# Gated cross-attention and sign-weight feed-forward layer with layer norms

A Trainium2 kernel in raw Bass, and a series of changes to it. Each change is traced through the code, then its result is given.

The kernel takes 32 tiles of 128 rows, eight to a batch, through a layer norm, attention over 64 context keys, a gated residual, a second layer norm and a feed-forward product with the signs of the weights. The sync queue loads inputs and weights, stores results, and refills `kt_cur` and `kd_cur` with the keys of a batch. The tensor engine does transposes and matmuls into PSUM; the scalar engine makes the high halves of most fp16 splits, the exponentials and the weight signs; the vector engine does statistics, low halves and residual additions; gpsimd computes the reciprocal standard deviations, adds the bias and stores the keys to DRAM scratch. Tiles 0 and 1 run in a prologue and in 32 paired blocks that also prepare the remaining weights, tiles 2 and 3 enter their attention there, and seven loop passes of four steps follow. Every order between engines and transfers comes from counting semaphores, with thresholds that are constants or are computed from an index such as the tile's.

## The inputs

The reference program's inputs, by name, type and shape:

~~~text
x: float32 [4, 1024, 2048]
ctx_4096: float32 [4, 64, 2048]
g_xattn: float32 [1]
g_ffn: float32 [1]
L0_ffn_weight_real: float32 [2048, 2048]
L0_ffn_bias: float32 [2048]
~~~

## The kernel

This version passes the check below.

~~~python
import concourse.bass as bass
from concourse import mybir
from contextlib import ExitStack
P = 128
BANK = 512
GROUP = BANK // P
LN_SCALE = 2.0 ** 10
PROB_SCALE = 2.0 ** 14
KEY_TOP = 2.0 ** 14
EPS = 1e-5
def flamingo_gated_kernel(
    nc: bass.Bass,
    x: bass.AP,
    ctx_keys: bass.AP,
    g_xattn: bass.AP,
    g_ffn: bass.AP,
    weight: bass.AP,
    bias: bass.AP,
    out: bass.AP,
):
    F32, F16, I32 = mybir.dt.float32, mybir.dt.float16, mybir.dt.int32
    ALU = mybir.AluOpType
    ACT = mybir.ActivationFunctionType
    X = mybir.AxisListType.X
    NB, S, D = x.shape
    NKEY = ctx_keys.shape[1]
    DO = weight.shape[0]
    NT = NB * S // P
    ND = D // P
    NC = D // BANK
    NG = ND // GROUP
    NW = DO // P
    TILES_PER_BATCH = S // P
    RX, RW = 4, 3
    STEPS = 4
    LOOPS = (NT - 4) // STEPS
    BLOCKS = 16
    assert NKEY * 2 == P and D == DO and NC == 4 and NG == 4 and NB == 4
    assert TILES_PER_BATCH == 2 * STEPS and NT == 4 + STEPS * LOOPS
    x_t = x.rearrange("b (t p) d -> (b t) p d", p=P)
    out_t = out.rearrange("b (t p) d -> (b t) p d", p=P)
    ctx_t = ctx_keys.rearrange("(i b) k d -> i (b k) d", b=2)
    w_t = weight.rearrange("(t p) d -> t p d", p=P)
    X1T_AT = {0: [0, 1], 1: [2], 2: [3]}
    XT_AT = {4: 0, 5: 1, 6: 2, 7: 3}
    SCORES_AT, PT_AT = 8, 10
    C_AT = {11: 0, 12: 1, 13: 2, 14: 3}
    PAIR_XT = {4: (2, 0), 5: (2, 1), 6: (2, 2), 7: (2, 3), 16: (3, 0), 17: (3, 1), 18: (3, 2), 19: (3, 3)}
    PAIR_SCORES = {8: 2, 20: 3}
    PAIR_PT = {10: 2, 22: 3}
    PAIR_C = {11: (2, 0), 12: (2, 1), 13: (2, 2), 14: (2, 3), 23: (3, 0), 24: (3, 1), 25: (3, 2), 26: (3, 3)}
    PAIR_X1T = {28: [0, 1], 29: [2], 30: [3]}
    PAIR_ALPHA = {7: 1, 15: 2, 23: 3}
    PAIR_BLOCKS = 32
    def seq_xT(u):
        return {0: 0, 1: 12, 2: 24, 3: 28}[u] if isinstance(u, int) and u < 4 else u * 8 + 8
    def seq_x1T(u):
        return {0: 16, 1: 20, 2: 32}[u] if isinstance(u, int) and u < 3 else u * 8 + 12
    SEQ_KEYS = 4
    def seq_y(t, n):
        return 2 * n + t if isinstance(t, int) and t < 2 else t * 4 + n
    with ExitStack() as ctx:
        def sb(name, shape, dt=F32):
            return ctx.enter_context(nc.sbuf_tensor(name, shape, dt))
        def psum(name, shape):
            return ctx.enter_context(nc.psum_tensor(name, shape, F32))
        def sem(name):
            return ctx.enter_context(nc.semaphore(name))
        kt_dram = nc.dram_tensor("kt_dram", [NB, P, ND * P], F16, kind="Internal").ap()
        kd_dram = nc.dram_tensor("kd_dram", [NB, P, 2 * D], F16, kind="Internal").ap()
        wsign = sb("wsign", [P, ND, DO], F16)
        alpha_b = sb("alpha_b", [P, DO])
        bias_b = sb("bias_b", [P, DO])
        kt_cur = sb("kt_cur", [P, ND, P], F16)
        kd_cur = sb("kd_cur", [P, 2, D], F16)
        xr = sb("xr", [P, RX, D])
        x1t = sb("x1t", [P, 2, 2, D], F16)
        qt = sb("qt", [P, 2, D], F16)
        xn1 = sb("xn1", [P, D])
        xn2 = sb("xn2", [P, D])
        ytmp = sb("ytmp", [P, 2, BANK])
        wstage = sb("wstage", [P, RW, D])
        kts = sb("kts", [P, 2, ND, P], F16)
        khl = x1t
        ident = sb("ident", [P, P])
        ident16 = sb("ident16", [P, P], F16)
        ones = sb("ones", [P, P])
        alpha_in = sb("alpha_in", [P, GROUP, P])
        abs_sum = sb("abs_sum", [P, NW])
        logits = sb("logits", [P, NKEY])
        ex = sb("ex", [P, NKEY])
        prob = sb("prob", [P, 2, NKEY], F16)
        pt = sb("pt", [P, P], F16)
        st1 = sb("st1", [P, NC, 6])
        st2 = sb("st2", [P, NC, 6])
        mv1 = sb("mv1", [P, 2])
        mv2 = sb("mv2", [P, 2])
        ve1 = sb("ve1", [P, 1])
        ve2 = sb("ve2", [P, 1])
        r1 = sb("r1", [P, 1])
        r2 = sb("r2", [P, 1])
        neg_half = sb("neg_half", [P, 1])
        eps = sb("eps", [P, 1])
        row_max = sb("row_max", [P, 1])
        neg_max = sb("neg_max", [P, 1])
        sum_ex = sb("sum_ex", [P, 1])
        rec_ex = sb("rec_ex", [P, 1])
        coef = sb("coef", [P, 1])
        kmax2 = sb("kmax2", [P, 2])
        kmax = sb("kmax", [P, 1])
        kmax_all = sb("kmax_all", [P, 1])
        kpow = sb("kpow", [P, 1])
        kinv = sb("kinv", [P, 1])
        kscale = sb("kscale", [P, 1])
        lscale = sb("lscale", [P, 1])
        neg_lscale = sb("neg_lscale", [P, 1])
        gates = sb("gates", [P, 2])
        tanh_g = sb("tanh_g", [P, 2])
        gx = sb("gx", [P, 1])
        gy = sb("gy", [P, 1])
        y_ps = psum("y_ps", [P, 2, BANK])
        tr_ps = psum("tr_ps", [P, 2, BANK])
        c_ps = psum("c_ps", [P, 2, BANK])
        s_ps = psum("s_ps", [P, BANK])
        w_ps = psum("w_ps", [P, BANK])
        pt_ps = s_ps[:, 2 * P:2 * P + P // 2].bitcast(F16)
        consts_in = sem("consts_in")
        bias_in = sem("bias_in")
        ctx_in = [sem(f"ctx_in{i}") for i in range(2)]
        x_in = [sem(f"x_in{s}") for s in range(RX)]
        out_done = [sem(f"out_done{s}") for s in range(RX)]
        w_in = [sem(f"w_in{s}") for s in range(RW)]
        kts_stored = sem("kts_stored")
        khl_stored = sem("khl_stored")
        kt_in = sem("kt_in")
        kd_in = sem("kd_in")
        ones_set = sem("ones_set")
        ident_zero = sem("ident_zero")
        ident_set = sem("ident_set")
        ident16_set = sem("ident16_set")
        half_set = sem("half_set")
        kmax2_set = sem("kmax2_set")
        kmax_set = sem("kmax_set")
        kmax_all_set = sem("kmax_all_set")
        kchain = sem("kchain")
        tanh_set = sem("tanh_set")
        gchain = sem("gchain")
        khl_high = sem("khl_high")
        khl_low = sem("khl_low")
        k_high = sem("k_high")
        w_tr = sem("w_tr")
        w_signed = sem("w_signed")
        w_abs = sem("w_abs")
        alpha_in_set = sem("alpha_in_set")
        alpha_tr = sem("alpha_tr")
        alpha_set = sem("alpha_set")
        stats1 = sem("stats1")
        mv1_set = sem("mv1_set")
        ve1_set = sem("ve1_set")
        r1_set = sem("r1_set")
        xn1_set = sem("xn1_set")
        tr_full = sem("tr_full")
        tr_free = sem("tr_free")
        q_high = sem("q_high")
        scores_ready = sem("scores_ready")
        logits_set = sem("logits_set")
        max_set = sem("max_set")
        neg_max_set = sem("neg_max_set")
        ex_set = sem("ex_set")
        rec_set = sem("rec_set")
        coef_set = sem("coef_set")
        prob_high = sem("prob_high")
        prob_set = sem("prob_set")
        pt_full = sem("pt_full")
        pt_set = sem("pt_set")
        c_ready = sem("c_ready")
        x1_set = sem("x1_set")
        stats2 = sem("stats2")
        mv2_set = sem("mv2_set")
        ve2_set = sem("ve2_set")
        r2_set = sem("r2_set")
        xn2_set = sem("xn2_set")
        x1b_set = sem("x1b_set")
        x1_high = sem("x1_high")
        y_ready = sem("y_ready")
        y_scaled = sem("y_scaled")
        y_added = sem("y_added")
        def chunk(n):
            return slice(n * BANK, (n + 1) * BANK)
        block = ctx.enter_context(nc.Block())
        @block.sync
        def _(sp):
            sp.dma_start(gates[:, 0:1], g_xattn.partition_broadcast(P)).then_inc(consts_in, 16)
            sp.dma_start(gates[:, 1:2], g_ffn.partition_broadcast(P)).then_inc(consts_in, 16)
            sp.dma_start(xr[:, 0, :], x_t[0]).then_inc(x_in[0], 16)
            for i in range(2):
                sp.dma_start(xr[:, 2 + i, :], ctx_t[i]).then_inc(ctx_in[i], 16)
            def load_w(w):
                if w >= RW:
                    sp.wait_ge(w_tr, NG * (w - RW + 1))
                    sp.wait_ge(w_abs, w - RW + 1)
                sp.dma_start(wstage[:, w % RW, :], w_t[w]).then_inc(w_in[w % RW], 16)
            def load_kt(batch):
                sp.dma_start(kt_cur[:, :, :].rearrange("p a b -> p (a b)"), kt_dram[batch]).then_inc(kt_in, 16)
            def load_kd(batch):
                sp.dma_start(kd_cur[:, :, :].rearrange("p a b -> p (a b)"), kd_dram[batch]).then_inc(kd_in, 16)
            load_w(0)
            sp.dma_start(xr[:, 1, :], x_t[1]).then_inc(x_in[1], 16)
            sp.dma_start(bias_b[:, :], bias.partition_broadcast(P)).then_inc(bias_in, 16)
            load_w(1)
            load_w(2)
            sp.wait_ge(kts_stored, 32)
            load_kt(0)
            sp.wait_ge(khl_stored, 16 * 8)
            load_kd(0)
            for i in range(2):
                load_w(3 + i)
                sp.wait_ge(tr_full, SEQ_KEYS + NG * (i + 1))
                sp.wait_ge(khl_low, i + 1)
                sp.dma_start(xr[:, 2 + i, :], x_t[2 + i]).then_inc(x_in[2 + i], 16)
            for w in range(5, NW):
                load_w(w)
            def store(u, r):
                sp.wait_ge(y_added, 7 if isinstance(u, int) and u == 0 else u * NC + NC)
                sp.dma_start(out_t[u], xr[:, r, :]).then_inc(out_done[r], 16)
            def reload(u, r, times):
                sp.wait_ge(out_done[r], times * 16)
                sp.dma_start(xr[:, r, :], x_t[u + RX]).then_inc(x_in[r], 16)
            store(0, 0)
            reload(0, 0, 1)
            with sp.Fori(0, LOOPS - 1) as i:
                for j in range(STEPS):
                    u, r = i * STEPS + (1 + j), (1 + j) % RX
                    store(u, r)
                    reload(u, r, i + (1 if j < 3 else 2))
                batch = (i + 2) // 2
                sp.wait_ge(scores_ready, i * STEPS + 2 * STEPS)
                load_kt(batch)
                sp.wait_ge(c_ready, i * STEPS * NC + 2 * STEPS * NC)
                load_kd(batch)
            for u in range(NT - RX - 3, NT - RX):
                store(u, u % RX)
                reload(u, u % RX, u // RX + 1)
            for r in range(RX):
                store(NT - RX + r, r)
            for r in range(RX):
                sp.wait_ge(out_done[r], 16 * (NT // RX))
        @block.gpsimd
        def _(pool):
            nc.gpsimd.memset(ident[:, :], 0.0).then_inc(ident_zero, 1)
            pool.wait_ge(ident_zero, 1)
            nc.gpsimd.affine_select(out=ident[:, :], in_=ident[:, :], compare_op=ALU.not_equal, fill=1.0, base=0,
                                    pattern=[[-1, P]], channel_multiplier=1).then_inc(ident_set, 1)
            nc.gpsimd.memset(neg_half[:, :], -0.5).then_inc(half_set, 1)
            nc.gpsimd.memset(eps[:, :], EPS).then_inc(half_set, 1)
            pool.wait_ge(half_set, 2)
            def rstd(u, mv, ve, r, mv_set, ve_set, r_set):
                pool.wait_ge(mv_set, u + 1)
                nc.gpsimd.tensor_tensor(ve[:, :], mv[:, 1:2], eps[:, :], ALU.add).then_inc(ve_set, 1)
                pool.wait_ge(ve_set, u + 1)
                nc.gpsimd.tensor_tensor(r[:, :], ve[:, :], neg_half[:, :], ALU.pow).then_inc(r_set, 1)
            def rstd1(u):
                rstd(u, mv1, ve1, r1, mv1_set, ve1_set, r1_set)
            def rstd2(u):
                rstd(u, mv2, ve2, r2, mv2_set, ve2_set, r2_set)
            def add_bias(u, r):
                pool.wait_ge(xn2_set, u + 1)
                nc.gpsimd.tensor_tensor(xr[:, r, :], xr[:, r, :], bias_b[:, :], ALU.add).then_inc(x1b_set, 1)
            pool.wait_ge(kmax_set, 1)
            nc.gpsimd.partition_all_reduce(kmax_all[:, :], kmax[:, :], P, bass.bass_isa.ReduceOp.max).then_inc(kmax_all_set, 1)
            rstd1(0)
            for i in range(2):
                pool.wait_ge(khl_low, i + 1)
                for b in range(2):
                    for c in range(2):
                        pool.dma_start(kd_dram[2 * i + b, NKEY * c:NKEY * (c + 1), :],
                                       khl[NKEY * b:NKEY * (b + 1), i, :, :].rearrange("p a b -> p (a b)")).then_inc(khl_stored, 16)
                pool.wait_ge(tr_free, SEQ_KEYS + NG * (i + 1))
                pool.dma_start(kt_dram[2 * i:2 * i + 2].rearrange("b p n -> p b n"),
                               kts[:, :, :, :].rearrange("p b a k -> p b (a k)")).then_inc(kts_stored, 16)
            rstd1(1)
            pool.wait_ge(gchain, 3)
            for u in range(2):
                rstd2(u)
                add_bias(u, u)
            for u in range(2, 4):
                rstd1(u)
                rstd2(u)
                add_bias(u, u)
            with pool.Fori(0, LOOPS) as i:
                for j in range(STEPS):
                    u = i * STEPS + (STEPS + j)
                    rstd1(u)
                    rstd2(u)
                    add_bias(u, j)
        @block.scalar
        def _(act):
            def high_group(dst, g, seq, done):
                act.wait_ge(tr_full, seq + g + 1)
                nc.scalar.activation(dst[:, chunk(g)], tr_ps[:, g % 2, :], ACT.Copy, scale=LN_SCALE).then_inc(done, 1)
            def high_x(u, g):
                if g == 0 and not (isinstance(u, int) and u == 0):
                    act.wait_ge(scores_ready, u)
                high_group(qt[:, 0, :], g, seq_xT(u), q_high)
            def high_x1(u, g, slot):
                if g == 0:
                    if not isinstance(u, int) or u >= 4:
                        act.wait_ge(y_ready, u * NC - NC)
                    elif u >= 2:
                        act.wait_ge(y_ready, 7 + u - 2)
                high_group(x1t[:, slot, 0, :], g, seq_x1T(u), x1_high)
            def exp(u):
                act.wait_ge(neg_max_set, u + 1)
                nc.scalar.activation(ex[:, :], logits[:, :], ACT.Exp, bias=neg_max[:, :], scale=lscale[:, :],
                                     accum_out=sum_ex[:, :]).then_inc(ex_set, 1)
            def copy_pt(u):
                act.wait_ge(pt_full, u + 1)
                nc.scalar.copy(pt[:, :], pt_ps).then_inc(pt_set, 1)
            def sign_group(m):
                w, g = m // NG, m % NG
                act.wait_ge(w_tr, m + 1)
                src = y_ps[:, m % 2, :] if m < 16 else w_ps[:, :]
                nc.scalar.activation(wsign[:, GROUP * g:GROUP * (g + 1), P * w:P * (w + 1)],
                                     src.rearrange("p (a b) -> p a b", a=GROUP), ACT.Sign).then_inc(w_signed, 1)
            def key_high(i, g):
                act.wait_ge(tr_full, SEQ_KEYS + NG * i + g + 1)
                if i == 1 and g == 0:
                    act.wait_ge(kts_stored, 16)
                src = tr_ps[:, g % 2, :].rearrange("p (a b k) -> p b a k", a=GROUP, b=2)
                for b in range(2):
                    last = nc.scalar.activation(kts[:, b, GROUP * g:GROUP * (g + 1), 0:NKEY], src[:, b], ACT.Copy,
                                                scale=kscale[:, :])
                last.then_inc(k_high, 1)
            act.wait_ge(consts_in, 32)
            nc.scalar.activation(tanh_g[:, :], gates[:, :], ACT.Tanh).then_inc(tanh_set, 1)
            for g in range(NG):
                high_x(0, g)
            act.wait_ge(kchain, 4)
            for i in range(2):
                act.wait_ge(ctx_in[i], 16)
                nc.scalar.activation(khl[:, i, 0, :], xr[:, 2 + i, :], ACT.Copy, scale=kscale[:, :]).then_inc(khl_high, 1)
                for g in range(NG):
                    key_high(i, g)
            for m in range(8):
                sign_group(m)
            exp(0)
            for g in range(NG):
                high_x(1, g)
            for m in range(8, 12):
                sign_group(m)
            copy_pt(0)
            exp(1)
            for m in range(12, 16):
                sign_group(m)
            act.wait_ge(c_ready, NC)
            copy_pt(1)
            for g in range(NG):
                high_x1(0, g, 0)
            for g in range(NG):
                high_x1(1, g, 1)
            for k in range(PAIR_BLOCKS):
                if k < 24:
                    sign_group(16 + 2 * k)
                    sign_group(17 + 2 * k)
                if k in PAIR_XT:
                    high_x(*PAIR_XT[k])
                if k in PAIR_SCORES:
                    exp(PAIR_SCORES[k])
                if k in PAIR_PT:
                    act.wait_ge(c_ready, NC * PAIR_PT[k])
                    copy_pt(PAIR_PT[k])
                for g in PAIR_X1T.get(k, []):
                    high_x1(2, g, 0)
            def step(t, r, attention=True):
                for g in range(NG):
                    high_x1(t + 1, g, (r + 1) % 2)
                if attention:
                    for g in range(NG):
                        high_x(t + 2, g)
                    exp(t + 2)
                    act.wait_ge(c_ready, t * NC + 2 * NC)
                    copy_pt(t + 2)
            with act.Fori(0, LOOPS) as i:
                for j in range(STEPS):
                    step(i * STEPS + (2 + j), (2 + j) % 4)
            step(NT - 2, (NT - 2) % 4, attention=False)
        @block.vector
        def _(dve):
            def norm_stats1(u, r, n):
                if n == 0:
                    dve.wait_ge(x_in[r], 16 if isinstance(u, int) and u < 4 else load_count(u, r))
                nc.vector.bn_stats(st1[:, n, :], xr[:, r, chunk(n)]).then_inc(stats1, 1)
            def load_count(u, r):
                return (u - r) * (16 // RX) + 16
            def stats1_done(u):
                dve.wait_ge(stats1, u * NC + NC)
            def stats2_done(u):
                dve.wait_ge(stats2, u * NC + NC)
            def norm_mean1(u):
                nc.vector.bn_aggr(mv1[:, :], st1[:, :, :].rearrange("p a b -> p (a b)")).then_inc(mv1_set, 1)
            def normalise1(u, r):
                dve.wait_ge(r1_set, u + 1)
                nc.vector.tensor_scalar(xn1[:, :], xr[:, r, :], mv1[:, 0:1], r1[:, 0:1], ALU.subtract,
                                        ALU.mult).then_inc(xn1_set, 1)
            def norm_mean2(u):
                nc.vector.bn_aggr(mv2[:, :], st2[:, :, :].rearrange("p a b -> p (a b)")).then_inc(mv2_set, 1)
            def normalise2(u, r):
                dve.wait_ge(r2_set, u + 1)
                nc.vector.tensor_scalar(xn2[:, :], xr[:, r, :], mv2[:, 0:1], r2[:, 0:1], ALU.subtract,
                                        ALU.mult).then_inc(xn2_set, 1)
            def low_x(u, g):
                dve.wait_ge(q_high, u * NG + (g + 1))
                nc.vector.scalar_tensor_tensor(out=qt[:, 1, chunk(g)], in0=tr_ps[:, g % 2, :], scalar=LN_SCALE,
                                               in1=qt[:, 0, chunk(g)], op0=ALU.mult, op1=ALU.subtract).then_inc(tr_free, 1)
            def low_x1(u, g, slot):
                dve.wait_ge(x1_high, u * NG + (g + 1))
                nc.vector.scalar_tensor_tensor(out=x1t[:, slot, 1, chunk(g)], in0=tr_ps[:, g % 2, :], scalar=LN_SCALE,
                                               in1=x1t[:, slot, 0, chunk(g)], op0=ALU.mult,
                                               op1=ALU.subtract).then_inc(tr_free, 1)
            def max_logits(u):
                dve.wait_ge(scores_ready, u + 1)
                nc.vector.tensor_reduce(logits[:, :], s_ps[:, 0:P].rearrange("p (h k) -> p k h", h=2), X,
                                        ALU.add).then_inc(logits_set, 1)
                dve.wait_ge(logits_set, u + 1)
                nc.vector.tensor_reduce(row_max[:, :], logits[:, :], X, ALU.max).then_inc(max_set, 1)
                dve.wait_ge(max_set, u + 1)
                nc.vector.tensor_scalar(neg_max[:, :], row_max[:, :], neg_lscale[:, 0:1], None,
                                        ALU.mult).then_inc(neg_max_set, 1)
            def split_probs(u):
                dve.wait_ge(ex_set, u + 1)
                nc.vector.tensor_scalar(prob[:, 0, :], ex[:, :], PROB_SCALE, None, ALU.mult).then_inc(prob_high, 1)
                nc.vector.reciprocal(rec_ex[:, :], sum_ex[:, :]).then_inc(rec_set, 1)
                dve.wait_ge(prob_high, u + 1)
                nc.vector.scalar_tensor_tensor(out=prob[:, 1, :], in0=ex[:, :], scalar=PROB_SCALE, in1=prob[:, 0, :],
                                               op0=ALU.mult, op1=ALU.subtract).then_inc(prob_set, 1)
                dve.wait_ge(rec_set, u + 1)
                nc.vector.tensor_scalar(coef[:, :], rec_ex[:, :], gx[:, 0:1], None, ALU.mult).then_inc(coef_set, 1)
            def add_attention(u, r, n):
                dve.wait_ge(c_ready, u * NC + (n + 1))
                if n == 0:
                    dve.wait_ge(coef_set, u + 1)
                nc.vector.scalar_tensor_tensor(out=xr[:, r, chunk(n)], in0=c_ps[:, n % 2, :], scalar=coef[:, 0:1],
                                               in1=xr[:, r, chunk(n)], op0=ALU.mult, op1=ALU.add).then_inc(x1_set, 1)
            def norm_stats2(u, r, n):
                dve.wait_ge(x1_set, u * NC + (n + 1))
                nc.vector.bn_stats(st2[:, n, :], xr[:, r, chunk(n)]).then_inc(stats2, 1)
            def scale_y(t, n, r):
                k = seq_y(t, n)
                bank = (t if isinstance(t, int) and t < 2 else n) % 2
                dve.wait_ge(y_ready, k + 1)
                nc.vector.tensor_tensor(ytmp[:, bank, :], y_ps[:, bank, :], alpha_b[:, chunk(n)],
                                        ALU.mult).then_inc(y_scaled, 1)
            def add_y(t, n, r):
                k = seq_y(t, n)
                bank = (t if isinstance(t, int) and t < 2 else n) % 2
                dve.wait_ge(y_scaled, k + 1)
                dve.wait_ge(x1b_set, t + 1)
                nc.vector.tensor_tensor(xr[:, r, chunk(n)], ytmp[:, bank, :], xr[:, r, chunk(n)],
                                        ALU.add).then_inc(y_added, 1)
            def finish_y(t, n, r):
                scale_y(t, n, r)
                add_y(t, n, r)
            def sum_abs(w):
                dve.wait_ge(w_in[w % RW], 16 * (w // RW + 1))
                nc.vector.tensor_reduce(abs_sum[:, w:w + 1], wstage[:, w % RW, :], X, ALU.add,
                                        apply_absolute_value=True).then_inc(w_abs, 1)
            def spread_alpha(w):
                dve.wait_ge(w_abs, w + 1)
                if w >= GROUP:
                    dve.wait_ge(alpha_tr, w // GROUP)
                nc.vector.tensor_scalar(alpha_in[:, w % GROUP, :], ones[:, :], abs_sum[:, w:w + 1], None,
                                        ALU.mult).then_inc(alpha_in_set, 1)
            def take_alpha(n):
                dve.wait_ge(alpha_tr, n + 1)
                nc.vector.tensor_scalar(alpha_b[:, chunk(n)], w_ps[:, :], gy[:, 0:1], None, ALU.mult).then_inc(alpha_set, 1)
            def key_low(i, g):
                dve.wait_ge(k_high, NG * i + g + 1)
                src = tr_ps[:, g % 2, :].rearrange("p (a b k) -> p b a k", a=GROUP, b=2)
                for b in range(2):
                    dst = kts[:, b, GROUP * g:GROUP * (g + 1), :]
                    last = nc.vector.scalar_tensor_tensor(out=dst[:, :, NKEY:], in0=src[:, b], scalar=kscale[:, 0:1],
                                                          in1=dst[:, :, 0:NKEY], op0=ALU.mult, op1=ALU.subtract)
                last.then_inc(tr_free, 1)
            nc.vector.memset(ones[:, :], 1.0).then_inc(ones_set, 1)
            for n in range(NC):
                norm_stats1(0, 0, n)
            stats1_done(0)
            norm_mean1(0)
            for i in range(2):
                dve.wait_ge(ctx_in[i], 16)
                nc.vector.tensor_reduce(kmax2[:, i:i + 1], xr[:, 2 + i, :], X, ALU.max,
                                        apply_absolute_value=True).then_inc(kmax2_set, 1)
            dve.wait_ge(kmax2_set, 2)
            nc.vector.tensor_reduce(kmax[:, :], kmax2[:, :], X, ALU.max).then_inc(kmax_set, 1)
            normalise1(0, 0)
            dve.wait_ge(kmax_all_set, 1)
            nc.vector.tensor_scalar(kpow[:, :].bitcast(I32), kmax_all[:, :].bitcast(I32), 0x7F800000, None,
                                    ALU.bitwise_and).then_inc(kchain, 1)
            dve.wait_ge(kchain, 1)
            nc.vector.tensor_scalar(kinv[:, :], kpow[:, :], 2.0 ** -90, 1.0 / KEY_TOP, ALU.max, ALU.mult).then_inc(kchain, 1)
            dve.wait_ge(kchain, 2)
            nc.vector.reciprocal(kscale[:, :], kinv[:, :]).then_inc(kchain, 1)
            dve.wait_ge(kchain, 3)
            nc.vector.tensor_scalar(lscale[:, :], kinv[:, :], 1.0 / LN_SCALE, None, ALU.mult).then_inc(kchain, 1)
            nc.vector.tensor_scalar(neg_lscale[:, :], kinv[:, :], -1.0 / LN_SCALE, None, ALU.mult).then_inc(kchain, 1)
            dve.wait_ge(tanh_set, 1)
            nc.vector.tensor_scalar(gx[:, :], tanh_g[:, 0:1], kinv[:, 0:1], 1.0 / PROB_SCALE, ALU.mult,
                                    ALU.mult).then_inc(gchain, 1)
            nc.vector.tensor_scalar(gy[:, :], tanh_g[:, 1:2], 1.0 / (D * LN_SCALE), None, ALU.mult).then_inc(gchain, 1)
            dve.wait_ge(kchain, 5)
            dve.wait_ge(gchain, 2)
            for g in range(NG):
                low_x(0, g)
            for i in range(2):
                dve.wait_ge(khl_high, i + 1)
                nc.vector.scalar_tensor_tensor(out=khl[:, i, 1, :], in0=xr[:, 2 + i, :], scalar=kscale[:, 0:1],
                                               in1=khl[:, i, 0, :], op0=ALU.mult, op1=ALU.subtract).then_inc(khl_low, 1)
                for g in range(NG):
                    key_low(i, g)
            dve.wait_ge(ident_set, 1)
            nc.vector.tensor_copy(ident16[:, :], ident[:, :]).then_inc(ident16_set, 1)
            dve.wait_ge(ones_set, 1)
            sum_abs(0)
            for n in range(NC):
                norm_stats1(1, 1, n)
            stats1_done(1)
            norm_mean1(1)
            spread_alpha(0)
            sum_abs(1)
            normalise1(1, 1)
            spread_alpha(1)
            dve.wait_ge(bias_in, 16)
            nc.vector.tensor_scalar(bias_b[:, :], bias_b[:, :], tanh_g[:, 1:2], None, ALU.mult).then_inc(gchain, 1)
            max_logits(0)
            for g in range(NG):
                low_x(1, g)
            split_probs(0)
            sum_abs(2)
            for n in range(NC):
                add_attention(0, 0, n)
            spread_alpha(2)
            max_logits(1)
            for n in range(NC):
                norm_stats2(0, 0, n)
            stats2_done(0)
            norm_mean2(0)
            split_probs(1)
            sum_abs(3)
            normalise2(0, 0)
            spread_alpha(3)
            for n in range(NC):
                low_x1(0, n, 0)
            for n in range(NC):
                add_attention(1, 1, n)
            take_alpha(0)
            for n in range(NC):
                norm_stats2(1, 1, n)
            stats2_done(1)
            norm_mean2(1)
            normalise2(1, 1)
            for n in range(NC):
                low_x1(1, n, 1)
            for k in range(PAIR_BLOCKS):
                if k < 24 and k % 2 == 0:
                    w = GROUP + k // 2
                    sum_abs(w)
                    spread_alpha(w)
                if k in (2, 14):
                    u = 2 if k == 2 else 3
                    for n in range(NC):
                        norm_stats1(u, u, n)
                    stats1_done(u)
                    norm_mean1(u)
                if k == 15:
                    normalise2(2, 2)
                if k in (3, 15):
                    u = 2 if k == 3 else 3
                    normalise1(u, u)
                if k in PAIR_XT:
                    low_x(*PAIR_XT[k])
                if k in PAIR_SCORES:
                    max_logits(PAIR_SCORES[k])
                    split_probs(PAIR_SCORES[k])
                if k in PAIR_C:
                    u, n = PAIR_C[k]
                    add_attention(u, u, n)
                    norm_stats2(u, u, n)
                    if n == NC - 1:
                        stats2_done(u)
                        norm_mean2(u)
                if k in PAIR_ALPHA:
                    take_alpha(PAIR_ALPHA[k])
                if k % 4 == 3:
                    if k == 3:
                        dve.wait_ge(alpha_set, 1)
                    if k in (11, 19, 27):
                        dve.wait_ge(alpha_set, k // 8 + 1)
                    finish_y(k // 4 % 2, k // 8, k // 4 % 2)
                for g in PAIR_X1T.get(k, []):
                    low_x1(2, g, 0)
            normalise2(3, 3)
            def step(t, r, x1=True, attention=True):
                a, ra = t + 2, (r + 2) % RX
                slot = (r + 1) % 2
                if x1:
                    low_x1(t + 1, 0, slot)
                if attention:
                    norm_stats1(a, ra, 0)
                    norm_stats1(a, ra, 1)
                if x1:
                    low_x1(t + 1, 1, slot)
                if attention:
                    norm_stats1(a, ra, 2)
                    norm_stats1(a, ra, 3)
                if attention:
                    stats1_done(a)
                if x1:
                    low_x1(t + 1, 2, slot)
                if attention:
                    norm_mean1(a)
                if x1:
                    low_x1(t + 1, 3, slot)
                if attention:
                    normalise1(a, ra)
                finish_y(t, 0, r)
                if attention:
                    for g in range(3):
                        low_x(a, g)
                finish_y(t, 1, r)
                if attention:
                    low_x(a, 3)
                    max_logits(a)
                    split_probs(a)
                    add_attention(a, ra, 0)
                if attention:
                    norm_stats2(a, ra, 0)
                    for n in range(1, NC):
                        add_attention(a, ra, n)
                        norm_stats2(a, ra, n)
                    stats2_done(a)
                finish_y(t, 2, r)
                if attention:
                    norm_mean2(a)
                    normalise2(a, ra)
                finish_y(t, 3, r)
            with dve.Fori(0, LOOPS) as i:
                for j in range(STEPS):
                    step(i * STEPS + (2 + j), (2 + j) % RX)
            step(NT - 2, (NT - 2) % RX, attention=False)
            step(NT - 1, (NT - 1) % RX, x1=False, attention=False)
        @block.tensor
        def _(pe):
            def transposes(src, dst, done):
                for b in range(GROUP):
                    last = nc.tensor.transpose(dst[:, P * b:P * (b + 1)], src[:, P * b:P * (b + 1)], ident[:, :])
                last.then_inc(done, 1)
            def through_bank(src, seq, g):
                if not (isinstance(seq, int) and seq + g < 2):
                    pe.wait_ge(tr_free, seq + (g - 1))
                transposes(src, tr_ps[:, g % 2, :], tr_full)
            def transpose_x(u, g):
                if g == 0:
                    pe.wait_ge(xn1_set, u + 1)
                through_bank(xn1[:, chunk(g)], seq_xT(u), g)
            def transpose_x1(u, g):
                if g == 0:
                    pe.wait_ge(xn2_set, u + 1)
                through_bank(xn2[:, chunk(g)], seq_x1T(u), g)
            def transpose_keys(i, g):
                if g == 0:
                    pe.wait_ge(ctx_in[i], 16)
                through_bank(xr[:, 2 + i, chunk(g)], SEQ_KEYS + NG * i, g)
            def transpose_w(m):
                w, g = m // NG, m % NG
                if g == 0:
                    pe.wait_ge(w_in[w % RW], 16 * (w // RW + 1))
                if 2 <= m < 16:
                    pe.wait_ge(w_signed, m - 1)
                elif m > 16:
                    pe.wait_ge(w_signed, m)
                if m >= 16 and m % 16 == 0:
                    pe.wait_ge(alpha_set, m // 16)
                transposes(wstage[:, w % RW, chunk(g)], y_ps[:, m % 2, :] if m < 16 else w_ps[:, :], w_tr)
            def transpose_alpha(n):
                pe.wait_ge(alpha_in_set, GROUP * (n + 1))
                if n > 0:
                    pe.wait_ge(w_signed, 16 * (n + 1))
                transposes(alpha_in[:, :, :].rearrange("p a b -> p (a b)"), w_ps[:, :], alpha_tr)
            def scores(u):
                pe.wait_ge(tr_free, seq_xT(u) + NG)
                for k in range(ND):
                    for part in range(2):
                        last = nc.tensor.matmul(s_ps[:, 0:P], qt[:, part, P * k:P * (k + 1)], kt_cur[:, k, :],
                                                start=(k == 0 and part == 0), stop=(k == ND - 1 and part == 1))
                last.then_inc(scores_ready, 1)
            def transpose_probs(u):
                pe.wait_ge(prob_set, u + 1)
                nc.tensor.transpose(pt_ps, prob[:, :, :].rearrange("p a b -> p (a b)"), ident16[:, :]).then_inc(pt_full, 1)
            def attend(u, n):
                if n == 0:
                    pe.wait_ge(pt_set, u + 1)
                if not (isinstance(u, int) and u == 0 and n < 2):
                    pe.wait_ge(x1_set, u * NC + (n - 1))
                for part in range(2):
                    last = nc.tensor.matmul(c_ps[:, n % 2, :], pt[:, :], kd_cur[:, part, chunk(n)],
                                            start=(part == 0), stop=(part == 1))
                last.then_inc(c_ready, 1)
            def ffn_block(bank, slot, n, q):
                for k in range(4 * q, 4 * q + 4):
                    for part in range(2):
                        last = nc.tensor.matmul(y_ps[:, bank, :], x1t[:, slot, part, P * k:P * (k + 1)],
                                                wsign[:, k, chunk(n)], start=(k == 0 and part == 0),
                                                stop=(k == ND - 1 and part == 1))
                if q == 3:
                    last.then_inc(y_ready, 1)
            pe.wait_ge(ident_set, 1)
            for g in range(NG):
                transpose_x(0, g)
            for i in range(2):
                for g in range(NG):
                    transpose_keys(i, g)
            for m in range(8):
                transpose_w(m)
            pe.wait_ge(kt_in, 16)
            scores(0)
            for g in range(NG):
                transpose_x(1, g)
            for m in range(8, 12):
                transpose_w(m)
            pe.wait_ge(ident16_set, 1)
            transpose_probs(0)
            pe.wait_ge(kd_in, 16)
            for n in range(NC):
                attend(0, n)
            scores(1)
            for m in range(12, 16):
                transpose_w(m)
            transpose_probs(1)
            for g in range(NG):
                transpose_x1(0, g)
            for n in range(NC):
                attend(1, n)
            transpose_alpha(0)
            for g in range(NG):
                transpose_x1(1, g)
            for k in range(PAIR_BLOCKS):
                n, tile, q = k // 8, k // 4 % 2, k % 4
                if q == 0:
                    if tile == 0:
                        pe.wait_ge(w_signed, 16 * (n + 1))
                    if n == 0:
                        pe.wait_ge(tr_free, seq_x1T(tile) + NG)
                    if n > 0:
                        pe.wait_ge(y_scaled, 2 * n + tile - 1)
                ffn_block(tile, tile, n, q)
                if k < 24:
                    transpose_w(16 + 2 * k)
                    transpose_w(17 + 2 * k)
                if k in PAIR_ALPHA:
                    transpose_alpha(PAIR_ALPHA[k])
                if k in PAIR_XT:
                    transpose_x(*PAIR_XT[k])
                if k in PAIR_SCORES:
                    scores(PAIR_SCORES[k])
                if k in PAIR_PT:
                    transpose_probs(PAIR_PT[k])
                if k in PAIR_C:
                    attend(*PAIR_C[k])
                for g in PAIR_X1T.get(k, []):
                    transpose_x1(2, g)
            def step(t, r, x1=True, attention=True, keys=None):
                pe.wait_ge(tr_free, seq_x1T(t) + NG)
                for k in range(BLOCKS):
                    n, q = k // 4, k % 4
                    if q == 0:
                        pe.wait_ge(y_scaled, t * NC + (n - 1))
                    ffn_block(n % 2, r % 2, n, q)
                    if x1:
                        for g in X1T_AT.get(k, []):
                            transpose_x1(t + 1, g)
                    if attention:
                        if k in XT_AT:
                            transpose_x(t + 2, XT_AT[k])
                        if k == SCORES_AT:
                            if keys is not None:
                                pe.wait_ge(kt_in, keys)
                            scores(t + 2)
                        if k == PT_AT:
                            transpose_probs(t + 2)
                        if k in C_AT:
                            if C_AT[k] == 0 and keys is not None:
                                pe.wait_ge(kd_in, keys)
                            attend(t + 2, C_AT[k])
            with pe.Fori(0, LOOPS) as i:
                for j in range(STEPS):
                    step(i * STEPS + (2 + j), (2 + j) % RX, keys=i * 16 + 16 if j == 0 else None)
            step(NT - 2, (NT - 2) % RX, attention=False)
            step(NT - 1, (NT - 1) % RX, x1=False, attention=False)
_INS = ['x', 'ctx_4096', 'g_xattn', 'g_ffn', 'L0_ffn_weight_real', 'L0_ffn_bias']
_OUTS = [((4, 1024, 2048), 'float32')]
def kernel(**inputs):
    import numpy as _np
    import concourse.bacc as _bacc
    from concourse import mybir as _mybir
    from concourse.bass_utils import run_bass_kernel_spmd as _run
    nc = _bacc.Bacc("TRN2", target_bir_lowering=False, num_devices=1)
    arrays, args = {}, []
    for name in _INS:
        a = _np.ascontiguousarray(inputs[name])
        arrays[f"in_{name}_dram"] = a
        args.append(nc.dram_tensor(f"in_{name}_dram", a.shape, _mybir.dt.from_np(a.dtype), kind="ExternalInput").ap())
    for i, (shape, dtype) in enumerate(_OUTS):
        dt = _mybir.dt.from_np(_np.dtype(dtype))
        args.append(nc.dram_tensor(f"out_{i}_dram", shape, dt, kind="ExternalOutput").ap())
    flamingo_gated_kernel(nc, *args)
    r = _run(nc, [arrays], core_ids=[0])
    got = tuple(r.results[0][f"out_{i}_dram"] for i in range(len(_OUTS)))
    return got[0]
~~~

## The check

Each version is built for the chip and then run in the instruction-level simulator with its race detector on. The run must end, and the outputs must be finite and agree with the reference within bounds. A version can fail by a data race (a PSUM bank conflict among them), a semaphore race, a deadlock, NaN or inf, wrong values, a read of memory that it has not written, or a refusal by the build. The simulator fills memory that was never written with NaN and refuses most reads of bytes that still belong to an earlier tile.

## Change 1, to the kernel above

~~~diff
--- before.py
+++ after.py
@@ -132,6 +132,8 @@
         w_in = [sem(f"w_in{s}") for s in range(RW)]
         kts_stored = sem("kts_stored")
         khl_stored = sem("khl_stored")
+        kt_first = sem("kt_first")
+        kd_first = sem("kd_first")
         kt_in = sem("kt_in")
         kd_in = sem("kd_in")
         ones_set = sem("ones_set")
@@ -200,19 +202,11 @@
                     sp.wait_ge(w_tr, NG * (w - RW + 1))
                     sp.wait_ge(w_abs, w - RW + 1)
                 sp.dma_start(wstage[:, w % RW, :], w_t[w]).then_inc(w_in[w % RW], 16)
-            def load_kt(batch):
-                sp.dma_start(kt_cur[:, :, :].rearrange("p a b -> p (a b)"), kt_dram[batch]).then_inc(kt_in, 16)
-            def load_kd(batch):
-                sp.dma_start(kd_cur[:, :, :].rearrange("p a b -> p (a b)"), kd_dram[batch]).then_inc(kd_in, 16)
             load_w(0)
             sp.dma_start(xr[:, 1, :], x_t[1]).then_inc(x_in[1], 16)
             sp.dma_start(bias_b[:, :], bias.partition_broadcast(P)).then_inc(bias_in, 16)
             load_w(1)
             load_w(2)
-            sp.wait_ge(kts_stored, 32)
-            load_kt(0)
-            sp.wait_ge(khl_stored, 16 * 8)
-            load_kd(0)
             for i in range(2):
                 load_w(3 + i)
                 sp.wait_ge(tr_full, SEQ_KEYS + NG * (i + 1))
@@ -235,9 +229,9 @@
                     reload(u, r, i + (1 if j < 3 else 2))
                 batch = (i + 2) // 2
                 sp.wait_ge(scores_ready, i * STEPS + 2 * STEPS)
-                load_kt(batch)
+                sp.dma_start(kt_cur[:, :, :].rearrange("p a b -> p (a b)"), kt_dram[batch]).then_inc(kt_in, 16)
                 sp.wait_ge(c_ready, i * STEPS * NC + 2 * STEPS * NC)
-                load_kd(batch)
+                sp.dma_start(kd_cur[:, :, :].rearrange("p a b -> p (a b)"), kd_dram[batch]).then_inc(kd_in, 16)
             for u in range(NT - RX - 3, NT - RX):
                 store(u, u % RX)
                 reload(u, u % RX, u // RX + 1)
@@ -278,6 +272,10 @@
                 pool.wait_ge(tr_free, SEQ_KEYS + NG * (i + 1))
                 pool.dma_start(kt_dram[2 * i:2 * i + 2].rearrange("b p n -> p b n"),
                                kts[:, :, :, :].rearrange("p b a k -> p b (a k)")).then_inc(kts_stored, 16)
+            pool.wait_ge(kts_stored, 32)
+            pool.dma_start(kt_cur[:, :, :].rearrange("p a b -> p (a b)"), kt_dram[0]).then_inc(kt_first, 16)
+            pool.wait_ge(khl_stored, 16 * 8)
+            pool.dma_start(kd_cur[:, :, :].rearrange("p a b -> p (a b)"), kd_dram[0]).then_inc(kd_first, 16)
             rstd1(1)
             pool.wait_ge(gchain, 3)
             for u in range(2):
@@ -721,7 +719,7 @@
                     transpose_keys(i, g)
             for m in range(8):
                 transpose_w(m)
-            pe.wait_ge(kt_in, 16)
+            pe.wait_ge(kt_first, 16)
             scores(0)
             for g in range(NG):
                 transpose_x(1, g)
@@ -729,7 +727,7 @@
                 transpose_w(m)
             pe.wait_ge(ident16_set, 1)
             transpose_probs(0)
-            pe.wait_ge(kd_in, 16)
+            pe.wait_ge(kd_first, 16)
             for n in range(NC):
                 attend(0, n)
             scores(1)
@@ -793,7 +791,7 @@
                             attend(t + 2, C_AT[k])
             with pe.Fori(0, LOOPS) as i:
                 for j in range(STEPS):
-                    step(i * STEPS + (2 + j), (2 + j) % RX, keys=i * 16 + 16 if j == 0 else None)
+                    step(i * STEPS + (2 + j), (2 + j) % RX, keys=i * 16 if j == 0 else None)
             step(NT - 2, (NT - 2) % RX, attention=False)
             step(NT - 1, (NT - 1) % RX, x1=False, attention=False)
 _INS = ['x', 'ctx_4096', 'g_xattn', 'g_ffn', 'L0_ffn_weight_real', 'L0_ffn_bias']
~~~

The first loads of `kt_cur` and `kd_cur` move from the sync queue to the gpsimd queue under new semaphores `kt_first` and `kd_first`, and the tensor engine's loop threshold becomes `i * 16`. Two things are to be checked: whether `kt_in` and `kd_in` at `i * 16` admit exactly the batch each loop pass needs, and whether `khl_stored` still orders the `khl` stores before `high_x1` overwrites `x1t`.

Sync pass `i` loads `kt_dram[batch]` with `batch = (i + 2) // 2`, and `kt_in` now counts these loads alone, so it stands at 16(i+1) after pass `i`. Tensor pass `i` scores tiles 4i+4 to 4i+7 of batch (i+1)//2, and 16i is reached by load i-1, whose batch is the same. Pass 0 waits for 0, but `scores(0)` has waited `kt_first` at 16 and `attend(0, n)` has waited `kd_first` at 16. Load `i` follows `scores_ready` at 4i+8, so no tile still needs the old keys; `kd_cur` follows `c_ready` at 16i+32, four per tile. The gpsimd wait for `kts_stored` at 32 precedes `kt_first`, so the sync loop also reads finished DRAM.

Eight stores of 16 take `khl_stored` to 128, and gpsimd waits for that before the `kd_first` load. The tensor queue then runs `attend(0, n)`, `c_ready` reaches `NC`, and the scalar queue waits for it ahead of `high_x1(0, g, 0)`. All reads of `khl` precede the overwrite. `rstd1(1)` now stands behind these waits, but its consumer `normalise1(1, 1)` follows every `key_low`, so no circle forms.

Verdict: it passes the check.

Result: the version passed the check.

## Change 2, to the kernel above

~~~diff
--- before.py
+++ after.py
@@ -793,7 +793,7 @@
                             attend(t + 2, C_AT[k])
             with pe.Fori(0, LOOPS) as i:
                 for j in range(STEPS):
-                    step(i * STEPS + (2 + j), (2 + j) % RX, keys=i * 16 + 16 if j == 0 else None)
+                    step(i * STEPS + (2 + j), (2 + j) % RX, keys=i * 16 if j == 0 else None)
             step(NT - 2, (NT - 2) % RX, attention=False)
             step(NT - 1, (NT - 1) % RX, x1=False, attention=False)
 _INS = ['x', 'ctx_4096', 'g_xattn', 'g_ffn', 'L0_ffn_weight_real', 'L0_ffn_bias']
~~~

The threshold that the tensor engine passes as `keys` in its loop changes from `i * 16 + 16` to `i * 16`. Two things are to be checked: whether the `kt_in` wait holds `scores` until the batch it needs is in `kt_cur`, and whether the `kd_in` wait holds `attend` until the matching batch is in `kd_cur`.

The sync queue issues `load_kt(0)` before its loop, so `kt_in` is 16 once batch 0 has landed, and pass 0 of that loop brings batch 1 and 32. Tensor pass 0 scores tiles 4 to 7 of batch 0; its wait for 0 holds nothing, but `scores(0)` has waited for 16 already. Pass 1 opens with `scores(8)`, the first tile of batch 1, since `TILES_PER_BATCH` is 8. Its wait is now 16, which `load_kt(0)` alone satisfied. The load of batch 1 waits `scores_ready` at 8, which `scores(7)` supplies, so it does not wait for `scores(8)`, and `scores(8)` does not wait for it. The matmuls read `kt_cur` while that transfer is free to write it: a data race, and on a chip possibly old or mixed keys for tile 8.

`attend(8, 0)` waits `kd_in` at 16, met by `load_kd(0)`, while the load issued at `c_ready` 32 is the one that brings 32. `kd_cur` has the same fault. A step scores in block 8 and attends from block 11, so `kt_cur` is met first.

Verdict: it fails with a data race.

Result: the version failed with a data race.

~~~text
RaceCondition: Single-core race (core 0)
READ(kt_cur) without proper synchronization with prior op WRITE(kt_cur) that updates kt_in to 32, but this READ only waited on kt_in >= 16. The prior op is SDMA packets on HWDGE queue of SP (qSPDynamicHW) engines 0,1,2,3,4,5,6,7,8,9,10,11,12,13,14,15 (#37 on engine 0).
Prior Instruction I-217 :  SP DMACopy out=[dt.float16@kt_cur_set:[[2048, 128], [1, 2048]], R64[SP_bcreg0_lo:SP_bcreg0_hi]] in=[dt.float16@kt_dram_set:R[SP_tmp_215][[2048, 128], [1, 2048]], R64[SP_bcreg0_lo:SP_bcreg0_hi]] queue=qSPDynamicHW mode=Copy oob_is_err=True cce_op=AluOpType.bypass single_packet=False ant_dge_precooked=True  update:S[kt_in]+=16
[cut]
~~~

## Change 3, on top of change 1

~~~diff
--- before.py
+++ after.py
@@ -594,6 +594,8 @@
                     if k in (11, 19, 27):
                         dve.wait_ge(alpha_set, k // 8 + 1)
                     finish_y(k // 4 % 2, k // 8, k // 4 % 2)
+                if k == 15:
+                    normalise2(2, 2)
                 for g in PAIR_X1T.get(k, []):
                     low_x1(2, g, 0)
             normalise2(3, 3)
@@ -610,8 +612,6 @@
                 if attention:
                     norm_stats1(a, ra, 2)
                     norm_stats1(a, ra, 3)
-                if attention:
-                    stats1_done(a)
                 if x1:
                     low_x1(t + 1, 2, slot)
                 if attention:
@@ -630,6 +630,7 @@
                     max_logits(a)
                     split_probs(a)
                     add_attention(a, ra, 0)
+                finish_y(t, 2, r)
                 if attention:
                     norm_stats2(a, ra, 0)
                     for n in range(1, NC):
~~~

On the vector engine, a `normalise2(2, 2)` call is added at `k == 15`, `stats1_done(a)` is removed from `step`, and a `finish_y(t, 2, r)` call is added after `add_attention(a, ra, 0)`. Two things are to be checked: whether `xn2_set`, `y_scaled` and `y_added` advance as their waits assume, and whether `norm_mean1` reads `st1` only after its `bn_stats` writes complete.

`xn2_set` is 2 when the paired blocks begin, and block 15 now calls `normalise2(2, 2)` twice, since the loop already holds that call above `normalise1(u, u)`. The count is 4 with `normalise2(3, 3)` not yet run. On gpsimd, `rstd2(3)` waits `mv2_set` at 4, from block 26, and raises `r2_set` to 4. Next comes `add_bias(3, 3)`, whose wait for `xn2_set` at 4 is already met, and it writes `xr[:, 3, :]`. `normalise2(3, 3)` waits only `r2_set` at 4 and reads that slot; the vector queue's latest `x1b_set` wait is for 2, in `add_y`. The read of `xr` and the bias addition race. In `step`, the doubled `finish_y(t, 2, r)` also raises `y_scaled` and `y_added` by 5 per tile and adds chunk 2 twice.

`norm_mean1(a)` reads `st1` behind four `bn_stats`, with `low_x1(t + 1, 2, slot)` between. That call's `x1_high` wait reaches back only to `low_x1(t + 1, 0, slot)`, so no semaphore wait covers the last write. Both `step` faults lie behind `normalise2(3, 3)` on the in-order vector queue, so the race on `xr` is met first.

Verdict: it fails with a data race.

Result: the version failed with a data race.

~~~text
RaceCondition: Single-core race (core 0)
READ(xr) without proper synchronization with prior op WRITE(xr) which is Pool instruction #44, but this READ is only synchronized with Pool instructions through #43.
Prior Instruction I-320 :  PL TensorTensor wait:S[xn2_set]>=4 out=[dt.float32@xr_set+6144:[[8192, 128], [1, 2048]]] in=[dt.float32@xr_set+6144:[[8192, 128], [1, 2048]], dt.float32@bias_b_set:[[2048, 128], [1, 2048]]] op=AluOpType.add  update:S[x1b_set]++1
[cut]
~~~
